# Attention output projection: from the three-term fp32r split to a direct fp32 matmul, with its buffers, semaphores, weight load and item schedule

A Trainium2 kernel in raw Bass, reviewed for correctness before it was run.

## The reference

~~~python
import numpy as np
import jax
import jax.numpy as jnp
def _softmax(x, axis=-1):
    return jax.nn.softmax(x, axis=axis)
def _gelu(x):
    return jax.nn.gelu(x, approximate=True)
def _silu(x):
    return jax.nn.silu(x)
def _sigmoid(x):
    return jax.nn.sigmoid(x)
def _layernorm(x, axis=-1, eps=1e-05):
    m = jnp.mean(x, axis=axis, keepdims=True)
    v = jnp.var(x, axis=axis, keepdims=True)
    return (x - m) / jnp.sqrt(v + eps)
def _scatter_add(tgt, idx, src, axis=0):
    return tgt.at[idx].add(src)
def _segment_sum(src, seg, n):
    return jax.ops.segment_sum(src, seg, n)
kernel_name = 'mk_prb_d1_jaxref_r4_5bc7a8'
def setup_inputs(seed: int=0):
    np.random.seed(seed)
    _w = jnp.asarray
    def _L0_attn_setup():
        import jax, jax.numpy as jnp
        import numpy as np
        D_MODEL = 256
        N_HEADS = 16
        D_HEAD = D_MODEL // N_HEADS
        WIN = 64
        NEG_INF = -1e+30
        def _band_mask(nb: int):
            ti = jnp.arange(WIN)[:, None]
            tj = jnp.arange(2 * WIN)[None, :]
            base = (tj >= ti + 1) & (tj <= ti + WIN)
            first = base & (tj >= WIN)
            rest = jnp.broadcast_to(base, (nb - 1, WIN, 2 * WIN))
            return jnp.concatenate([first[None], rest], axis=0)
        key = jax.random.key(seed)
        k1, k2, k3 = jax.random.split(key, 3)
        B, L = (4, 1024)
        x = jax.random.normal(k1, (B, L, D_MODEL), dtype=jnp.float32)
        w_qkv = jax.random.normal(k2, (D_MODEL, 3 * D_MODEL), dtype=jnp.float32) * (1.0 / np.sqrt(D_MODEL))
        w_out = jax.random.normal(k3, (D_MODEL, D_MODEL), dtype=jnp.float32) * (1.0 / np.sqrt(D_MODEL))
        return {'x': x, 'w_qkv': w_qkv, 'w_out': w_out}
    _L0_attn_in = _L0_attn_setup()
    def _L0_ffn_setup():
        import jax, jax.numpy as jnp
        import numpy as np
        E = 8
        K = 2
        CAP_FACTOR = 1.0
        key = jax.random.key(seed)
        k0, k1, k2, k3 = jax.random.split(key, 4)
        B, S, M, H = (4, 512, 256, 1024)
        x = jax.random.normal(k0, (B, S, M), jnp.float32)
        wg = jax.random.normal(k1, (M, E), jnp.float32) * 0.02
        w1 = jax.random.normal(k2, (E, M, H), jnp.float32) * 0.02
        b1 = jnp.zeros((E, H), jnp.float32)
        w2 = jax.random.normal(k3, (E, H, M), jnp.float32) * 0.02
        b2 = jnp.zeros((E, M), jnp.float32)
        return {'x': x, 'wg': wg, 'w1': w1, 'b1': b1, 'w2': w2, 'b2': b2}
    _L0_ffn_in = _L0_ffn_setup()
    _d = {'L0_attn_x': _L0_attn_in['x'], 'L0_attn_w_qkv': _L0_attn_in['w_qkv'], 'L0_attn_w_out': _L0_attn_in['w_out'], 'L0_ffn_wg': _L0_ffn_in['wg'], 'L0_ffn_w1': _L0_ffn_in['w1'], 'L0_ffn_b1': _L0_ffn_in['b1'], 'L0_ffn_w2': _L0_ffn_in['w2'], 'L0_ffn_b2': _L0_ffn_in['b2']}
    _x0 = _d['L0_attn_x']
    _d['L0_attn_x'] = jax.random.normal(jax.random.fold_in(jax.random.key(seed), 1), (4, 1024, 256), dtype=_x0.dtype)
    del _x0
    return _d
def reference(L0_attn_x, L0_attn_w_qkv, L0_attn_w_out, L0_ffn_wg, L0_ffn_w1, L0_ffn_b1, L0_ffn_w2, L0_ffn_b2):
    def _L0_attn_ref(x, w_qkv, w_out):
        import jax, jax.numpy as jnp
        import numpy as np
        D_MODEL = 256
        N_HEADS = 16
        D_HEAD = D_MODEL // N_HEADS
        WIN = 64
        NEG_INF = -1e+30
        def _band_mask(nb: int):
            ti = jnp.arange(WIN)[:, None]
            tj = jnp.arange(2 * WIN)[None, :]
            base = (tj >= ti + 1) & (tj <= ti + WIN)
            first = base & (tj >= WIN)
            rest = jnp.broadcast_to(base, (nb - 1, WIN, 2 * WIN))
            return jnp.concatenate([first[None], rest], axis=0)
        B, L, D = x.shape
        nb = L // WIN
        qkv = (x @ w_qkv).reshape(B, L, 3, N_HEADS, D_HEAD)
        q, k, v = (qkv[:, :, 0], qkv[:, :, 1], qkv[:, :, 2])
        def to_blocks(t):
            return t.transpose(0, 2, 1, 3).reshape(B, N_HEADS, nb, WIN, D_HEAD)
        qb, kb, vb = (to_blocks(q), to_blocks(k), to_blocks(v))
        zero_blk = jnp.zeros_like(kb[:, :, :1])
        k_kv = jnp.concatenate([jnp.concatenate([zero_blk, kb[:, :, :-1]], axis=2), kb], axis=3)
        v_kv = jnp.concatenate([jnp.concatenate([zero_blk, vb[:, :, :-1]], axis=2), vb], axis=3)
        scale = 1.0 / np.sqrt(D_HEAD)
        scores = jnp.einsum('bhnqd,bhnkd->bhnqk', qb, k_kv) * scale
        scores = jnp.where(_band_mask(nb), scores, NEG_INF)
        attn = jax.nn.softmax(scores, axis=-1)
        ob = jnp.einsum('bhnqk,bhnkd->bhnqd', attn, v_kv)
        out = ob.reshape(B, N_HEADS, L, D_HEAD).transpose(0, 2, 1, 3).reshape(B, L, D)
        return out @ w_out
    def _L0_ffn_ref(x, wg, w1, b1, w2, b2):
        import jax, jax.numpy as jnp
        import numpy as np
        E = 8
        K = 2
        CAP_FACTOR = 1.0
        B, S, M = x.shape
        N = B * S
        capacity = int(CAP_FACTOR * K * N // E)
        xt = x.reshape(N, M)
        logits = xt @ wg
        scores = jax.nn.softmax(logits, axis=-1)
        topv, topi = jax.lax.top_k(scores, K)
        topv = topv / jnp.sum(topv, axis=-1, keepdims=True)
        masks = jax.nn.one_hot(topi.T, E, dtype=jnp.int32)
        flat = masks.reshape(K * N, E)
        locs = jnp.cumsum(flat, axis=0) - 1
        pos = jnp.sum(locs * flat, axis=-1).reshape(K, N).T
        valid = pos < capacity
        gate = topv * valid.astype(topv.dtype)
        pos_c = jnp.where(valid, pos, 0)
        xk = xt[:, None, :] * valid[..., None].astype(xt.dtype)
        disp = jnp.zeros((E, capacity, M), xt.dtype)
        disp = disp.at[topi, pos_c].add(xk)
        h = jax.nn.relu(jnp.einsum('ecm,emh->ech', disp, w1) + b1[:, None, :])
        y = jnp.einsum('ech,ehm->ecm', h, w2) + b2[:, None, :]
        out = jnp.sum(gate[..., None] * y[topi, pos_c], axis=1)
        return out.reshape(B, S, M)
    x = L0_attn_x
    xn = _layernorm(x, axis=-1)
    x = x + _L0_attn_ref(xn, L0_attn_w_qkv, L0_attn_w_out) + _L0_ffn_ref(xn, L0_ffn_wg, L0_ffn_w1, L0_ffn_b1, L0_ffn_w2, L0_ffn_b2)
    return x
_drawn_inputs = setup_inputs
def setup_inputs(seed=0):
    import zlib
    import numpy as np
    out = dict(_drawn_inputs(seed))
    spreads = {'L0_ffn_b1': (0.0, 0.1), 'L0_ffn_b2': (0.0, 0.1)}
    factors = {}
    for name, (base, spread) in spreads.items():
        noise = np.random.default_rng([zlib.crc32(name.encode()), seed]).standard_normal(out[name].shape)
        drawn = base * np.exp(spread * noise) if base else spread * noise
        out[name] = jnp.asarray(drawn.astype(out[name].dtype))
    for name, factor in factors.items():
        out[name] = (out[name] * factor).astype(out[name].dtype)
    return out
~~~

## The kernel before

This version passed the check below.

Parts that the change does not touch are left out, as marked.

~~~python
import concourse.bass as bass
from concourse import mybir
from contextlib import ExitStack
fp32 = mybir.dt.float32
fp32r = mybir.dt.float32r
bf16 = mybir.dt.bfloat16
u32 = mybir.dt.uint32
i32 = mybir.dt.int32
ALU = mybir.AluOpType
ACT = mybir.ActivationFunctionType
AX = mybir.AxisListType
P = 128
B, L, D = 4, 1024, 256
N = B * L
KD = D // P
NT = N // P
E, K, H = 8, 2, 1024
CAP = K * N // E
HC = H // P
ST = CAP // P
HALF = CAP // 2
NH, DH, WIN = 16, 16, 64
VP = 3 * DH
VW = NH // 2 * VP
NB = L // WIN
NEG = -1e30
EPS = 1e-5
BIG = 3e38
# ... lines 29 to 45 left out
def norm_phase(nc, m, x, xn_dram, wg, b1, w_qkv, w_out, w1):
    G, C = 4, 4
    TURNS = NT // (G * C)
    ctx = ExitStack()
    with ctx:
        sb = lambda n, s, d: ctx.enter_context(nc.sbuf_tensor(n, s, d))
        sem = lambda n: ctx.enter_context(nc.semaphore(n))
        ps = lambda n: ctx.enter_context(nc.psum_tensor(n, [P, 512], fp32))
# ... lines 54 to 62 left out
        WARM = 20
        PAIRS = TURNS * C // 2
        ROOTS_AT = (1, 3, 4)
        ON_DVE = [((0,), (0, 1))] * (PAIRS - 1) + [((0, 1, 2), (0, 1, 2))]
        ON_ACT = [((1, 2), (2,))] * (PAIRS - 1) + [((), (3,))]
        ON_POOL = [((3,), (3,))] * (PAIRS - 1) + [((3,), ())]
# ... lines 69 to 88 left out
        TD = KD * C
        def normalise(eng, n, tiles):
            i, c = n // C, n % C
            for j in tiles:
                eng.tensor_scalar(xnb[c][:, i * G + j, :], xin[c][:, i * G + j, :], mean[:, n, j:j + 1], rstd[:, n, j:j + 1],
                                  ALU.subtract, ALU.mult).then_inc(norm_done[c], 1)
        @block.sync
        def _(sp):
            for i in range(TURNS):
                for c in range(C):
                    t = (i * C + c) * G
                    sp.dma_start(xin[c][:, i * G:(i + 1) * G, :], xv[:, t:t + G, :]).then_inc(x_in[i * C + c], 16)
            sp.dma_start(m.raw_qkv[:, :, :], w_qkv.rearrange("(k p) n -> p k n", p=P)).then_inc(weights_in, 16)
            sp.dma_start(m.raw_out[:, :, :], w_out.rearrange("(k p) n -> p k n", p=P)).then_inc(weights_in, 16)
            sp.dma_start(m.raw1[:, :, :], w1[0].rearrange("(k p) h -> p k h", p=P)).then_inc(weights_in, 16)
            for i in range(TURNS):
                for c in range(C):
                    sp.wait_ge(norm_done[c], G * (i + 1))
                    t = (i * C + c) * G
                    sp.dma_start(xnv[:, t:t + G, :], xnb[c][:, i * G:(i + 1) * G, :]).then_inc(xn_out, 16)
            sp.wait_ge(weights_in, 48)
            sp.wait_ge(xn_out, 16 * TURNS * C)
        @block.gpsimd
        def _(pool):
# ... lines 113 to 129 left out
            for q in range(PAIRS):
                pool.wait_ge(rstd_done, q + 1)
                for h in range(2):
                    normalise(pool, 2 * q + h, ON_POOL[q][h])
            pool.wait_ge(weights_in, 48)
            pool.tensor_copy(m.wqkv_h[:, :, :], m.raw_qkv[:, :, :]).then_inc(w_high, 1)
            pool.wait_ge(xT_done, 4 + KD)
# ... lines 137 to 189 left out
        def _(act):
# ... lines 191 to 212 left out
            def logits_in(i):
                act.wait_ge(l_done, i + 1)
                act.activation(m.logits[:, i * C * G:(i + 1) * C * G, :].rearrange("p (c j) e -> p j c e", c=C),
                               psX[:, :].rearrange("p (j c r) -> p j c r", j=G, c=C)[:, :, :, 0:E],
                               ACT.Copy).then_inc(l_copied, 1)
            roots(0)
            for n in range(TURNS * C):
# ... lines 220 to 226 left out
                for k in range(KD):
                    act.wait_ge(t_done, (i + 1) * TD + c * KD + k + 1)
                    act.activation(xT[:, T_OF(n), k, :], psT[c % 2 * 2 + k][:, :], ACT.Copy).then_inc(xT_done, 1)
                if c == 1 and i:
                    logits_in(i - 1)
# ... lines 232 to 234 left out
        def _(pe):
# ... lines 236 to 242 left out
            for i in range(TURNS):
                for c in range(C):
                    pe.wait_ge(norm_done[c], G * (i + 1))
                    pe.wait_ge(xT_done, i * TD + KD * (c + 1))
                    for k in range(KD):
                        for j in range(G):
                            last = pe.transpose(psT[c % 2 * 2 + k][:, j * P:(j + 1) * P],
                                                xnb[c][:, i * G + j, k * P:(k + 1) * P], m.eye[:, :])
                        last.then_inc(t_done, 1)
                pe.wait_ge(xT_done, 4 + (i + 1) * TD)
                pe.wait_ge(lT_copied, i + 1)
                for k in range(KD):
                    for c in range(C):
                        last = pe.matmul(psL[32 * c:32 * c + E, :], wgs[:, k, :], xT[:, T_OF(i * C + c), k, :],
                                         start=(k == 0), stop=(k == KD - 1))
                last.then_inc(lT_done, 1)
                pe.wait_ge(lT_copied, i + 2)
                pe.wait_ge(l_copied, i + 1)
                for j in range(G):
                    last = pe.transpose(psX[:, j * P:(j + 1) * P], lT[:, j * P:(j + 1) * P], m.eye[:, :])
                last.then_inc(l_done, 1)
            pe.wait_ge(w_in, 16)
            pe.transpose(psB[:, 0:E * HC], raw_b1[:, :], m.eye[0:E * HC, 0:E * HC]).then_inc(b1_t, 1)
def route_phase(nc, m, xn_dram, w2, b2):
    C = K * NT
    ctx = ExitStack()
    with ctx:
        sb = lambda n, s, d: ctx.enter_context(nc.sbuf_tensor(n, s, d))
        sem = lambda n: ctx.enter_context(nc.semaphore(n))
        ps = lambda n: ctx.enter_context(nc.psum_tensor(n, [P, 512], fp32))
# ... lines 273 to 292 left out
        R = 16
# ... lines 294 to 297 left out
        BY_DVE, BY_POOL, BY_ACT = slice(0, 4), range(4, 7), range(7, R)
        tabp = sb("r_tabp", [P, E * ST], fp32)
        KEYS = KD * len(m.early_k)
        K_DVE = (5, 7)
        kst = sb("r_kst", [P, KEYS, L // 2], fp32)
        pre_ps, tot_ps, tab_ps = ps("r_pre"), ps("r_tot"), ps("r_tab")
        UT, UL = L // 2 // P, L // 2
# ... lines 305 to 311 left out
        sh_done = sem("r_sh_done")
        ex_done = sem("r_ex_done")
        oh_done = sem("r_oh_done")
        sums_done = sem("r_sums")
        hot_a, hot_b, hot_tile, hot_place = (sem(f"r_hot_{n}") for n in ("a", "b", "tile", "place"))
        late_in = sem("r_late_in")
        hot_used, wout_high = sem("r_hot_used"), sem("r_wout_high")
        pads = sem("r_pads")
        tab_done = sem("r_tab_done")
        block = ctx.enter_context(nc.Block())
        CONSTS = 7
        assert C // R == UT
        along = lambda t, g, rs: t[:, g * R + rs.start:g * R + rs.stop].unsqueeze(2)\
# ... lines 325 to 329 left out
        def _(sp):
# ... lines 331 to 337 left out
            for n in range(4):
                keys_out(n)
            sp.wait_ge(item_free, 2 * 2 + UT)
            sp.wait_ge(pads, 1)
            sp.dma_start(m.vs0[0:WIN, 1:UT, :], m.va0[WIN:P, 0:UT - 1, :]).then_inc(m.shift_in, 16)
            sp.dma_start(m.vs0[WIN:P, :, :], m.va0[0:WIN, :, :]).then_inc(m.shift_in, 16)
            for n in range(4, KEYS):
                keys_out(n)
        @block.gpsimd
        def _(pool):
# ... lines 348 to 362 left out
            for g in range(C // R):
                pool.wait_ge(hot_a, g + 1)
                if g >= 2:
                    pool.wait_ge(hot_used, g - 1)
                for r in BY_POOL:
                    ins = pool.tensor_scalar(ohV[:, g % 2, r, 0, :], ohA[:, g % 2, r, :], float((g * R + r) % NT), 0.0,
# ... lines 369 to 375 left out
        @block.scalar
        def _(act):
            act.wait_ge(consts, 2)
            act.activation(warm[:, :], iota_p[:, :], ACT.Exp, scale=0.0)
            act.wait_ge(sh_done, 1)
            act.activation(ex[:, :, :], shifted[:, :, :], ACT.Exp).then_inc(ex_done, 1)
            act.activation(m.wout_h[:, :, :], m.raw_out[:, :, :], ACT.Copy).then_inc(wout_high, 1)
            def key_copy(n):
                act.wait_ge(k_done, n + 1)
                key_copied(act.activation(kst[:, n, :], psK[n % 3][:, :], ACT.Copy), n)
            key_copy(0)
            key_copy(1)
            for n in range(4):
# ... lines 389 to 399 left out
            for g in range(C // R):
                act.wait_ge(hot_a, g + 1)
                if g >= 2:
                    act.wait_ge(hot_used, g - 1)
                for r in BY_ACT:
                    act.activation(ohV[:, g % 2, r, 0, :], ohA[:, g % 2, r, :], ACT.Copy, scale=float((g * R + r) % NT))
# ... lines 406 to 408 left out
                act.activation(value_cols(m.va0[:, g, :]),
                               psA[g % 2][:, 0:D].rearrange("p (h s d) -> p h s d", s=2, d=DH), ACT.Copy).then_inc(item_free, 1)
            for n in range(4, KEYS):
                if n not in K_DVE:
                    key_copy(n)
        @block.tensor
        def _(pe):
# ... lines 416 to 448 left out
            for g in range(C // R):
                if g + 1 < C // R:
                    values(g + 1)
                for part in (hot_b, hot_tile, hot_place):
                    pe.wait_ge(part, g + 1)
                for r in range(R):
                    last = pe.matmul(tab_ps[:, 0:2 * E * ST], ohB[:, g % 2, :, r],
                                     ohV[:, g % 2, r, :, :].rearrange("p a c -> p (a c)"), start=False, stop=False)
                last.then_inc(hot_used, 1)
                if g < KD:
                    keys(4, (g,))
# ... lines 460 to 463 left out
        def _(dve):
# ... lines 465 to 508 left out
            for g in range(C // R):
                if g >= 2:
                    dve.wait_ge(hot_used, g - 1)
                dve.tensor_tensor(ohA[:, g % 2, :, :], iota_a[:, :].unsqueeze(1).broadcast_to([P, R, E * ST]),
                                  along(abf[:, 0, :], g, slice(0, R)), ALU.is_equal).then_inc(hot_a, 1)
# ... lines 514 to 517 left out
            link(dve.tensor_scalar(valid[:, :], pos[:, :], float(CAP), None, ALU.is_lt))
            dve.tensor_tensor(m.gates[:, :], topv[:, :, :].rearrange("p k t -> p (k t)"), valid[:, :], ALU.mult)
            link(dve.tensor_tensor(kept[:, :], pos[:, :], valid[:, :], ALU.mult))
            link(dve.scalar_tensor_tensor(base[:, :], eid8[:, :, :].rearrange("p k t -> p (k t)"), float(CAP), kept[:, :],
                                          ALU.mult, ALU.add))
            link(dve.tensor_scalar(m.slots[:, :], base[:, :], float(E * CAP), None, ALU.add))
            dve.wait_ge(wout_high, 1)
            dve.tensor_tensor(m.wout_l[:, :, :], m.raw_out[:, :, :], m.wout_h[:, :, :].bitcast(fp32), ALU.subtract)
            dve.wait_ge(tab_done, 1)
            link(dve.tensor_copy(tabp[:, :], tab_ps[:, E * ST:2 * E * ST]))
            dve.scalar_tensor_tensor(m.token_of[:, :], tab_ps[:, 0:E * ST], float(P), tabp[:, :], ALU.mult, ALU.add)\
                .then_inc(m.tokens, 1)
            for n in K_DVE:
                dve.wait_ge(k_done, n + 1)
                key_copied(dve.tensor_copy(kst[:, n, :], psK[n % 3][:, :]), n)
def moe_phase(nc, m, xn_dram, w1, w2, y_dram):
    YR, FR = len(m.y_out), 4
    ctx = ExitStack()
    with ctx:
        sb = lambda n, s, d: ctx.enter_context(nc.sbuf_tensor(n, s, d))
        sem = lambda n: ctx.enter_context(nc.semaphore(n))
        ps = lambda n: ctx.enter_context(nc.psum_tensor(n, [P, 512], fp32))
# ... lines 540 to 560 left out
        U = 2 * HC
        TG = 2 * KD
        EARLY = {3: 0, 5: 1}
        LATE = {3: 2, 5: 3}
# ... lines 565 to 573 left out
        def _(sp):
            sp.sem_inc(raw1_in, 16)
            sp.sem_inc(raw2_in, 16)
            def body(e, last):
                if last:
                    ut = L // 2 // P
# ... lines 580 to 623 left out
        def _(act):
            def w1_high(e):
                act.wait_ge(raw1_in, (e + 1) * 16)
                act.activation(w1h[:, :, :], raw1[:, :, :], ACT.Copy).then_inc(w1h_done, 1)
            def x_high(e, groups):
                for g in groups:
                    act.wait_ge(t_done, e * TG + g + 1)
# ... lines 631 to 651 left out
        def _(dve):
            def w1_low(e):
                dve.wait_ge(w1h_done, e + 1)
                dve.tensor_tensor(w1l[:, :, :], raw1[:, :, :], w1h[:, :, :].bitcast(fp32), ALU.subtract)\
                    .then_inc(w1l_done, 1)
            def x_low(e, groups):
                for g in groups:
                    k, half = g % KD, g // KD
# ... lines 660 to 674 left out
            dve.wait_ge(m.k_out, 16 * KD * len(m.early_k))
            def body(e, last):
                for u in range(U):
                    dve.wait_ge(hh_done, e * U + u + 1)
                    dve.tensor_tensor(hl[:, u // HC, u % HC, :], hf[:, u % FR, :],
                                      hh[:, u // HC, u % HC, :].bitcast(fp32), ALU.subtract).then_inc(hl_done, 1)
                    if u in LATE:
                        x_low(e, (LATE[u],))
# ... lines 683 to 690 left out
        def _(pe):
            def transposes(e, groups):
                for g in groups:
                    k, half = g % KD, g // KD
                    pe.wait_ge(xl_done, e * TG + g + 1)
                    for j in range(ST // 2):
                        if k == 0:
                            pe.wait_ge(xg_in[half * ST // 2 + j], (e + 1) * 16)
                        last = pe.transpose(psT[g % 2][:, j * P:(j + 1) * P],
                                            xg[half * ST // 2 + j][:, k * P:(k + 1) * P], m.eye[:, :])
                    last.then_inc(t_done, 1)
            pe.sem_inc(xl_done, 2)
            pe.sem_inc(y_done, ST)
            for j in range(ST // 2):
                pe.wait_ge(xg_in[j], 16)
                for k in range(KD):
                    last = pe.transpose(psT[k][:, j * P:(j + 1) * P], xg[j][:, k * P:(k + 1) * P], m.eye[:, :])
                    if j == ST // 2 - 1:
                        last.then_inc(t_done, 1)
            def body(e, last):
                pe.wait_ge(w1h_done, e + 1)
                pe.wait_ge(w1l_done, e + 1)
                for u in range(U):
# ... lines 714 to 718 left out
                    split_products(pe, psF[u % 4][:, :],
                                   [(w1h[:, k, c * P:(c + 1) * P], w1l[:, k, c * P:(c + 1) * P],
                                     xh[:, k, cols], xl[:, k, cols]) for k in range(KD)]).then_inc(f_done, 1)
                    if u in LATE:
                        transposes(e, (LATE[u],))
# ... lines 724 to 736 left out
def attention_phase(nc, m, x, xn_dram, y_dram, out):
    UT = L // 2 // P
    UL = UT * P
    UB = UL // WIN
    BLK = 4
    STEPS = NH // 2 * UB // BLK
    UNITS = B * 2
    ALL = UNITS * STEPS
    GRP = 4
    GROUPS = ALL // GRP
    LAST_U, LAST_G = UNITS - 1, GROUPS - 1
    LAG_I, LAG_Q, LAG_RS, LAG_T, LAG_C, LAG_V, LAG_M, LAG_H = 1, 2, 2, 3, 4, 5, 8, 9
    LAG_YS, LAG_YA, LAST = 5, 6, 10
    ITEMS = [("x", 0), ("x", 1), ("q", 0), ("k", 0), ("q", 1), ("k", 1)] + \
        [("v", t) for t in range(UT)] + [("o", t) for t in range(UT)]
    NI = len(ITEMS)
    V_FIRST = 2 + 2 * KD
    O_FIRST = V_FIRST + UT
    PRO = NI - UT
    PARTS = {"x": UT, "q": 3 * KD, "k": 3 * KD, "o": 3 * KD, "v": 3 * KD}
    COST = {"x": 0.5, "q": 1, "k": 1, "o": 0.5, "v": 0.5}
    def plan(kinds, share):
        parts_at, done_at = [[] for _ in range(STEPS)], [[] for _ in range(STEPS)]
        at, spent = 0, 0
        for i, (kind, _) in enumerate(ITEMS):
            if kind not in kinds:
                continue
            for part in range(PARTS[kind]):
                while at < STEPS - 1 and spent >= sum(share[:at + 1]) - 1e-6:
                    at += 1
                parts_at[at].append((i, part))
                spent += COST[kind]
            done_at[at].append(i)
        return parts_at, done_at
    PLANS = (plan("xqkvo", [4, 0, 4, 4, 4, 4, 4, 4] + [3] * 8),
             plan("xqvo", [4, 0, 3, 3, 3, 3, 3, 3] + [3, 2, 2, 2, 2, 2, 2, 3]))
    def plan_of(w):
        return PLANS[1 if w + 1 >= m.early_k[0] else 0]
    def present(w, i):
        if ITEMS[i][0] == "k" and w + 1 in m.early_k:
            return False
        return 0 < w if ITEMS[i][0] == "o" else w < UNITS - 1
# ... lines 779 to 787 left out
    PR, PTR, YG = 8, 8, 4
    ctx = ExitStack()
    with ctx:
        sb = lambda n, s, d: ctx.enter_context(nc.sbuf_tensor(n, s, d))
        sem = lambda n: ctx.enter_context(nc.semaphore(n))
        ps = lambda n: ctx.enter_context(nc.psum_tensor(n, [P, 512], fp32))
# ... lines 794 to 805 left out
        rsum = sb("a_rsum", [P, 2 * GRP * BLK], fp32)
        rrow = [sb(f"a_rrow{i}", [P, 2 * GRP * BLK], fp32) for i in range(2)]
        rall = [sb(f"a_rall{i}", [P, BLK * WIN], fp32) for i in range(2)]
        wide = sb("a_wide", [P, BLK, P], fp32)
        fold = sb("a_fold", [P, WIN], fp32)
        pT = sb("a_pT", [P, PTR, BLK, P], fp32)
        of = sb("a_o", [P, 2, BLK * WIN], fp32)
        oTh = [sb(f"a_oTh{u}", [P, KD, UL], fp32r) for u in range(2)]
        oTl = [sb(f"a_oTl{u}", [P, KD, UL], fp32r) for u in range(2)]
        res = [sb(f"a_res{u}", [P, UT, D], fp32) for u in range(2)]
        yg = [sb(f"a_yg{i}", [P, D], fp32) for i in range(YG)]
        psA = [ps("a_psA0"), ps("a_psA1")]
        psS = [ps(f"a_psS{i}") for i in range(3)]
        bank_of = (0, 1, 0, 2)
        psR = psS[1][:, 0:BLK * WIN]
# ... lines 821 to 831 left out
        rr_in, rall_in = two("a_rr_in"), two("a_rall_in")
        t_done, pT_done = sem("a_t_done"), sem("a_pT_done")
        q_done = sem("a_q_done")
        zeroed, fold_done, wide_done, wide_out, pT_last, rall_last = (sem(f"a_{n}") for n in
            ("zeroed", "fold", "wide", "wide_out", "pT_last", "rall_last"))
        pv_done = sem("a_pv_done")
        o_full, o_high, o_low = (sem(f"a_o_{n}") for n in ("full", "high", "low"))
        res_in, res_out = two("a_res_in"), two("a_res_out")
        yg_in = [sem(f"a_yg_in{i}") for i in range(YG)]
        scaled, acc = sem("a_scaled"), sem("a_acc")
        rr_dram = nc.dram_tensor("recip_scratch", (2, 2 * GRP, BLK * WIN), fp32, kind="Internal").ap()
        xnv = xn_dram.rearrange("(t p) d -> p t d", p=P)
        xv = x.rearrange("b (t p) d -> p (b t) d", p=P)
        ov = out.rearrange("b (t p) d -> p (b t) d", p=P)
        block = ctx.enter_context(nc.Block())
        def lagged(t, lag):
            return t - lag if 0 <= t - lag < ALL else None
        def group_at(t, lag):
            g = lagged(t, lag)
            return g // GRP if g is not None and g % GRP == GRP - 1 else None
        def ended(t, lag=LAG_I):
            g = lagged(t, lag)
            return [] if g is None else \
                [(g // STEPS, i) + ITEMS[i] for i in plan_of(g // STEPS)[1][g % STEPS] if present(g // STEPS, i)]
        def o_cols(parts, n):
            w, i = n // (STEPS // GRP), n % (STEPS // GRP)
            return parts[w % 2][:, i % 2, (i // 2) * BLK * WIN:(i // 2 + 1) * BLK * WIN]
        @block.sync
        def _(sp):
            sp.sem_inc(xn_in, 32)
            sp.sem_inc(shift_in, 16)
            sp.wait_ge(m.k_out, 16 * KD * len(m.early_k))
            sp.dma_start(res[0][:, :, :], xv[:, 0:UT, :]).then_inc(res_in[0], 16)
            sp.dma_start(res[1][:, :, :], xv[:, UT:2 * UT, :]).then_inc(res_in[1], 16)
            def spread(n):
                r = n % 2
# ... lines 868 to 875 left out
                if n >= 2:
                    sp.wait_ge(o_full, n - 1)
                sp.dma_start(rall[r][:, :], rr_dram[r].unsqueeze(1).broadcast_to([2 * GRP, DH, BLK * WIN]))\
                    .then_inc(rall_in[r], 16)
            def shifts(u):
                sp.dma_start(vs[u][0:WIN, 0:1, :], va[1 - u][WIN:P, UT - 1:UT, :]).then_inc(shift_in, 16)
                sp.dma_start(vs[u][0:WIN, 1:UT, :], va[u][WIN:P, 0:UT - 1, :]).then_inc(shift_in, 16)
                sp.dma_start(vs[u][WIN:P, :, :], va[u][0:WIN, :, :]).then_inc(shift_in, 16)
            def freed(w, last_two):
                for i in last_two:
                    sp.wait_ge(item_free[bank_for[w, i]], count[w, i] + 1)
            def store(w):
                freed(w + 1, (NI - 2, NI - 1))
                sp.dma_start(ov[:, w * UT:(w + 1) * UT, :], res[w % 2][:, :, :]).then_inc(res_out[w % 2], 16)
            for w in range(UNITS):
                u, first, last = w % 2, w == 0, w == UNITS - 1
                if not last:
                    if not first:
                        sp.wait_ge(s_done, w * STEPS + GRP)
                    sp.dma_start(kT[1 - u][:, :, 0:WIN], kT[u][:, :, UL:UL + WIN]).then_inc(halo_in, 16)
                    if w + 1 in m.early_k:
                        n = m.early_k.index(w + 1) * KD
# ... lines 898 to 901 left out
                if w < UNITS - 2:
                    sp.wait_ge(item_done[1], count[w, 1] + 1)
                    sp.dma_start(xnr[:, :, :], xnv[:, (w + 2) * UT:(w + 3) * UT, :]).then_inc(xn_in, 16)
                if not first:
                    spread(4 * w - 1)
                if w > 1:
                    sp.wait_ge(res_out[u], 16 * (w // 2))
                    sp.dma_start(res[u][:, :, :], xv[:, w * UT:(w + 1) * UT, :]).then_inc(res_in[u], 16)
                spread(4 * w)
                spread(4 * w + 1)
# ... lines 912 to 918 left out
            for i in range(O_FIRST, NI):
                j = ITEMS[i][1]
                sp.wait_ge(item_free[bank_for[UNITS, i]], count[UNITS, i] + 1)
                sp.dma_start(ov[:, LAST_U * UT + j:LAST_U * UT + j + 1, :], res[LAST_U % 2][:, j:j + 1, :])\
                    .then_inc(res_out[LAST_U % 2], 16)
            for u in range(2):
                sp.wait_ge(res_out[u], 16 * (B - 1 + (UT if u == LAST_U % 2 else 1)))
        @block.gpsimd
        def _(pool):
# ... lines 928 to 934 left out
            for t in range(ALL + LAST):
# ... lines 936 to 963 left out
                        pool.wait_ge(item_free[bank_for[w, i]], count[w, i] + 1)
                        for s in range(2):
                            ins = pool.tensor_scalar(qz[(w + 1) % 2][:, j, :, s, :],
                                                     qp[:, j, :].rearrange("p (n t) -> p n t", n=UB),
                                                     parity[:, s:s + 1], 0.0, ALU.mult, ALU.add)
                        ins.then_inc(q_done, 1)
                n = group_at(t, LAG_H)
                if n is not None:
                    pool.wait_ge(o_full, n + 1)
                    pool.tensor_copy(o_cols(oTh, n), of[:, n % 2, :]).then_inc(o_high, 1)
                    pool.wait_ge(o_high, n + 1)
                    pool.tensor_tensor(o_cols(oTl, n), of[:, n % 2, :], o_cols(oTh, n).bitcast(fp32), ALU.subtract)\
                        .then_inc(o_low, 1)
        @block.scalar
        def _(act):
            for i in range(2):
                act.sem_inc(item_free[i], PRO // 2)
            act.sem_inc(x_high, KD)
            def read_item(w, i, kind, j):
# ... lines 983 to 985 left out
                if kind == "v" and j == 0:
                    act.wait_ge(shift_in, 48 * (w + 1))
                    if w > 0:
                        act.wait_ge(pv_done, w * (STEPS // GRP))
                act.wait_ge(item_done[bank], count[w, i] + 1)
                if kind == "x":
                    act.activation(xTh[:, j, :], psA[bank][:, :], ACT.Copy).then_inc(x_high, 1)
                elif kind == "q":
                    if w > 0:
                        act.wait_ge(q_done, KD * (w - 1) + j + 1)
                    act.activation(qp[:, j, :], psA[bank][:, :], ACT.Copy).then_inc(item_free[bank], 1)
                else:
                    act.activation(value_cols(va[u][:, j, :]), psA[bank][:, 0:D].rearrange("p (h s d) -> p h s d", s=2, d=DH),
                                   ACT.Copy).then_inc(item_free[bank], 1)
            for t in range(ALL):
                for w, i, kind, j in ended(t):
# ... lines 1002 to 1009 left out
            act.wait_ge(t_done, g + 1)
            act.activation(pT[:, g % PTR, :, :].rearrange("p c q -> p (c q)"), psP[g % 2][:, :], ACT.Copy).then_inc(pT_last, 1)
            act.wait_ge(o_full, LAST_G - 1)
            act.wait_ge(wide_out, 1)
            act.activation(rall[LAST_G % 2][:, :], psR[:, :], ACT.Copy).then_inc(rall_last, 1)
        @block.vector
        def _(dve):
            def add_out(w, i, j):
                u, bank = (w - 1) % 2, bank_for[w, i]
                if j == 0:
                    dve.wait_ge(acc, w * K * UT)
                dve.wait_ge(item_done[bank], count[w, i] + 1)
                dve.tensor_tensor(res[u][:, j, :], res[u][:, j, :], psA[bank][:, 0:D], ALU.add)\
                    .then_inc(item_free[bank], 1)
            def read_item(w, i, kind, j):
# ... lines 1025 to 1029 left out
                elif kind == "k":
                    dve.wait_ge(item_done[bank], count[w, i] + 1)
                    dve.tensor_copy(kT[u][:, j, WIN:WIN + UL], psA[bank][:, :]).then_inc(item_free[bank], 1)
                elif kind == "o":
                    add_out(w, i, j)
# ... lines 1035 to 1043 left out
            def multiply(n):
                dve.wait_ge(pv_done, n + 1)
                if n == LAST_G:
                    dve.wait_ge(rall_last, 1)
                else:
                    dve.wait_ge(rall_in[n % 2], 16 * (n // 2 + 1))
                if n >= 2:
                    dve.wait_ge(o_low, n - 1)
                dve.tensor_tensor(of[:, n % 2, :], psO[:, 0:BLK * WIN], rall[n % 2][:, :], ALU.mult).then_inc(o_full, 1)
            def reciprocals(n):
                half = n % 2
                if n == 0:
                    dve.wait_ge(rsum_done, 1)
                dve.wait_ge(exp_done, (n + 1) * GRP * BLK)
                dve.reciprocal(rsum[:, half * GRP * BLK:(half + 1) * GRP * BLK].rearrange("p (c j) -> p c j", j=BLK),
                               sums[:, half * GRP:(half + 1) * GRP, :]).then_inc(rsum_done, 1)
                dve.wait_ge(rsum_done, n + 2)
            def copy(g):
# ... lines 1062 to 1083 left out
            for s in range(2):
                rows = slice(s * WIN, (s + 1) * WIN)
                each = rsum[rows, LAST_G % 2 * GRP * BLK:(LAST_G % 2 + 1) * GRP * BLK].rearrange("p (c j) -> p j c", j=BLK)
                dve.tensor_copy(wide[rows, :, :].rearrange("p j (c s d) -> p j c s d", s=2, d=DH)[:, :, :, s, :],
                                each.unsqueeze(3).broadcast_to([WIN, BLK, GRP, DH])).then_inc(wide_done, 1)
            copy(ALL - 3)
            multiply(LAST_G - 1)
# ... lines 1091 to 1099 left out
        def _(pe):
            def product(w, i, parts, groups=None):
# ... lines 1102 to 1105 left out
                    pe.wait_ge(item_free[bank], n)
                if begins and kind == "x":
                    pe.wait_ge(xn_in, 16 * (w + 2))
                if begins and kind == "q" and j == 0:
                    pe.wait_ge(item_free[1 - bank], n)
                if kind == "o" and (groups or begins and j % (UT // 2) == 0):
                    pe.wait_ge(o_low, groups or (w - 1) * (STEPS // GRP) + 2 * (j // (UT // 2) + 1))
                out_ps = psA[bank]
                tile = slice(j * P, (j + 1) * P)
                for part in parts:
                    if kind == "x":
                        last = pe.transpose(out_ps[:, part * P:(part + 1) * P], xnr[:, part, j * P:(j + 1) * P],
                                            m.eye[:, :])
# ... lines 1119 to 1123 left out
                    xT = lambda low: xTl if low else xTh
                    if kind in "qk":
                        args = out_ps[:, :], wqkv(low_l), xT(low_r)[:, k, :]
                    elif kind == "v":
                        args = out_ps[:, 0:D], xT(low_l)[:, k, tile], wqkv(low_r)
                    else:
                        args = out_ps[:, 0:D], (oTl if low_l else oTh)[(w - 1) % 2][:, k, tile], \
                            (m.wout_l if low_r else m.wout_h)[:, k, cols]
                    last = pe.matmul(*args, start=part == 0, stop=part == 3 * KD - 1)
                if parts[-1] == PARTS[kind] - 1:
                    last.then_inc(item_done[bank], 1)
            for i in range(2):
                pe.sem_inc(item_done[i], PRO // 2)
            def scores(t):
                w, u, s = t // STEPS, t // STEPS % 2, t % STEPS
# ... lines 1139 to 1170 left out
            def values(n):
# ... lines 1172 to 1175 left out
                if n == LAST_G:
                    pe.wait_ge(pT_last, 1)
                pe.wait_ge(pT_done, (n + 1) * GRP - (1 if n == LAST_G else 0))
                if n > 0:
                    pe.wait_ge(o_full, n)
                for j in range(BLK):
                    blk = half * BLK + j
# ... lines 1183 to 1201 left out
                n = group_at(t, LAG_V)
                if n is not None:
                    values(n)
            turn(ALL - 3)
            values(LAST_G - 1)
            turn(ALL - 2)
            product(UNITS, O_FIRST, range(3 * KD))
            turn(ALL - 1)
            pe.wait_ge(fold_done, 1)
            pe.wait_ge(wide_done, 2)
            for j in range(BLK):
                ins = pe.matmul(psR[:, j * WIN:(j + 1) * WIN], wide[:, j, :], fold[:, :], start=True, stop=True)
            ins.then_inc(wide_out, 1)
            product(UNITS, O_FIRST + 1, range(3 * KD))
            values(LAST_G)
            for k in range(KD):
                for i in range(O_FIRST + UT // 2, NI):
                    product(UNITS, i, range(3 * k, 3 * k + 3), GROUPS - KD + 1 + k)
def build(nc, x, w_qkv, w_out, wg, w1, b1, w2, b2, out):
    ctx = ExitStack()
    with ctx:
        sb = lambda n, s, d: ctx.enter_context(nc.sbuf_tensor(n, s, d))
        xn_dram = nc.dram_tensor("xn_scratch", (N, D), fp32, kind="Internal").ap()
        y_dram = nc.dram_tensor("y_scratch", (E * CAP, D), fp32, kind="Internal").ap()
        m = Mem()
        Mem.passed = ctx.enter_context(nc.semaphore("waits_passed"))
        m.eye = sb("eye", [P, P], fp32)
        m.mask = sb("mask", [P, 2, 2 * WIN], fp32)
        m.logits = sb("logits", [P, NT, E], fp32)
        m.wqkv_h, m.wqkv_l = sb("wqkv_h", [P, KD, 3 * D], fp32r), sb("wqkv_l", [P, KD, 3 * D], fp32r)
        m.wout_h, m.wout_l = sb("wout_h", [P, KD, D], fp32r), sb("wout_l", [P, KD, D], fp32r)
        m.gates = sb("gates", [P, K * NT], fp32)
        m.slots = sb("slots", [P, K * NT], u32)
        m.token_of = sb("token_of", [P, E * ST], u32)
        m.yb = sb("y", [P, 4, D], fp32)
        m.y_out = [ctx.enter_context(nc.semaphore(f"y_out{i}")) for i in range(4)]
        tiles, tokens = L // 2 // P, L // 2
# ... lines 1239 to 1242 left out
        m.shift_in = ctx.enter_context(nc.semaphore("shift_in"))
        m.early_k = range(4, 2 * B)
        m.k_dram = nc.dram_tensor("k_scratch", (KD * len(m.early_k), P, tokens), fp32, kind="Internal").ap()
        m.k_out = ctx.enter_context(nc.semaphore("k_out"))
        with ExitStack() as inner:
            m.b1T = inner.enter_context(nc.sbuf_tensor("b1T", [P, E * HC], fp32))
            m.b2b = inner.enter_context(nc.sbuf_tensor("b2b", [P, E, D], fp32))
            m.raw1 = inner.enter_context(nc.sbuf_tensor("raw1", [P, KD, H], fp32))
            m.raw2 = inner.enter_context(nc.sbuf_tensor("raw2", [P, HC, D], fp32))
            m.w1h = inner.enter_context(nc.sbuf_tensor("w1h", [P, KD, H], fp32r))
            m.w1l = inner.enter_context(nc.sbuf_tensor("w1l", [P, KD, H], fp32r))
            m.xg = [inner.enter_context(nc.sbuf_tensor(f"xg{j}", [P, D], fp32)) for j in range(ST)]
            m.xg_in = [inner.enter_context(nc.semaphore(f"xg_in{j}")) for j in range(ST)]
            m.tokens = inner.enter_context(nc.semaphore("tokens"))
            with ExitStack() as early:
                m.raw_qkv = early.enter_context(nc.sbuf_tensor("raw_qkv", [P, KD, 3 * D], fp32))
                m.xTh0 = early.enter_context(nc.sbuf_tensor("xTh0", [P, KD, L // 2], fp32r))
                m.xTl0 = early.enter_context(nc.sbuf_tensor("xTl0", [P, KD, L // 2], fp32r))
                m.raw_out = early.enter_context(nc.sbuf_tensor("raw_out", [P, KD, D], fp32))
                m.xT = early.enter_context(nc.sbuf_tensor("xT", [P, 5, KD, tokens], fp32))
                m.xT_slot = lambda n: n if n <= 4 else n - 4
                norm_phase(nc, m, x, xn_dram, wg, b1, w_qkv, w_out, w1)
                route_phase(nc, m, xn_dram, w2, b2)
            moe_phase(nc, m, xn_dram, w1, w2, y_dram)
        attention_phase(nc, m, x, xn_dram, y_dram, out)
_INS = ['L0_attn_x', 'L0_attn_w_qkv', 'L0_attn_w_out', 'L0_ffn_wg', 'L0_ffn_w1', 'L0_ffn_b1', 'L0_ffn_w2',
        'L0_ffn_b2']
def kernel(**inputs):
# ... lines 1271 to 1276 left out
    for name in _INS:
        a = _np.ascontiguousarray(inputs[name])
        arrays[f"in_{name}"] = a
        args.append(nc.dram_tensor(f"in_{name}", a.shape, _mybir.dt.from_np(a.dtype), kind="ExternalInput").ap())
    o = nc.dram_tensor("out_0", (B, L, D), fp32, kind="ExternalOutput").ap()
# ... lines 1282 to 1285 left out
~~~

## The change

The output projection no longer splits its operands into high and low fp32r parts. Vector writes the normalised attention output straight into an fp32 `oT`, `w_out` is loaded once into a persistent fp32 `m.wout`, and each output tile takes `KD` fp32 matmuls instead of `3 * KD` fp32r ones. This removes the Pool copy and subtract, the staging buffer `of`, the semaphores `o_high`, `o_low` and `wout_high`, and several KiB of SBUF per partition. The item cost and the two step plans are reweighted for the slower matmul passes.

~~~diff
--- before.py
+++ after.py
@@ -98,9 +98,9 @@
                 for c in range(C):
                     t = (i * C + c) * G
                     sp.dma_start(xin[c][:, i * G:(i + 1) * G, :], xv[:, t:t + G, :]).then_inc(x_in[i * C + c], 16)
             sp.dma_start(m.raw_qkv[:, :, :], w_qkv.rearrange("(k p) n -> p k n", p=P)).then_inc(weights_in, 16)
-            sp.dma_start(m.raw_out[:, :, :], w_out.rearrange("(k p) n -> p k n", p=P)).then_inc(weights_in, 16)
+            sp.dma_start(m.wout[:, :, :], w_out.rearrange("(k p) n -> p k n", p=P)).then_inc(weights_in, 16)
             sp.dma_start(m.raw1[:, :, :], w1[0].rearrange("(k p) h -> p k h", p=P)).then_inc(weights_in, 16)
             for i in range(TURNS):
                 for c in range(C):
                     sp.wait_ge(norm_done[c], G * (i + 1))
@@ -314,9 +314,9 @@
         oh_done = sem("r_oh_done")
         sums_done = sem("r_sums")
         hot_a, hot_b, hot_tile, hot_place = (sem(f"r_hot_{n}") for n in ("a", "b", "tile", "place"))
         late_in = sem("r_late_in")
-        hot_used, wout_high = sem("r_hot_used"), sem("r_wout_high")
+        hot_used = sem("r_hot_used")
         pads = sem("r_pads")
         tab_done = sem("r_tab_done")
         block = ctx.enter_context(nc.Block())
         CONSTS = 7
@@ -378,9 +378,8 @@
             act.wait_ge(consts, 2)
             act.activation(warm[:, :], iota_p[:, :], ACT.Exp, scale=0.0)
             act.wait_ge(sh_done, 1)
             act.activation(ex[:, :, :], shifted[:, :, :], ACT.Exp).then_inc(ex_done, 1)
-            act.activation(m.wout_h[:, :, :], m.raw_out[:, :, :], ACT.Copy).then_inc(wout_high, 1)
             def key_copy(n):
                 act.wait_ge(k_done, n + 1)
                 key_copied(act.activation(kst[:, n, :], psK[n % 3][:, :], ACT.Copy), n)
             key_copy(0)
@@ -520,10 +519,8 @@
             link(dve.tensor_tensor(kept[:, :], pos[:, :], valid[:, :], ALU.mult))
             link(dve.scalar_tensor_tensor(base[:, :], eid8[:, :, :].rearrange("p k t -> p (k t)"), float(CAP), kept[:, :],
                                           ALU.mult, ALU.add))
             link(dve.tensor_scalar(m.slots[:, :], base[:, :], float(E * CAP), None, ALU.add))
-            dve.wait_ge(wout_high, 1)
-            dve.tensor_tensor(m.wout_l[:, :, :], m.raw_out[:, :, :], m.wout_h[:, :, :].bitcast(fp32), ALU.subtract)
             dve.wait_ge(tab_done, 1)
             link(dve.tensor_copy(tabp[:, :], tab_ps[:, E * ST:2 * E * ST]))
             dve.scalar_tensor_tensor(m.token_of[:, :], tab_ps[:, 0:E * ST], float(P), tabp[:, :], ALU.mult, ALU.add)\
                 .then_inc(m.tokens, 1)
@@ -744,18 +741,18 @@
     ALL = UNITS * STEPS
     GRP = 4
     GROUPS = ALL // GRP
     LAST_U, LAST_G = UNITS - 1, GROUPS - 1
-    LAG_I, LAG_Q, LAG_RS, LAG_T, LAG_C, LAG_V, LAG_M, LAG_H = 1, 2, 2, 3, 4, 5, 8, 9
+    LAG_I, LAG_Q, LAG_RS, LAG_T, LAG_C, LAG_V, LAG_M = 1, 2, 2, 3, 4, 5, 8
     LAG_YS, LAG_YA, LAST = 5, 6, 10
     ITEMS = [("x", 0), ("x", 1), ("q", 0), ("k", 0), ("q", 1), ("k", 1)] + \
         [("v", t) for t in range(UT)] + [("o", t) for t in range(UT)]
     NI = len(ITEMS)
     V_FIRST = 2 + 2 * KD
     O_FIRST = V_FIRST + UT
     PRO = NI - UT
-    PARTS = {"x": UT, "q": 3 * KD, "k": 3 * KD, "o": 3 * KD, "v": 3 * KD}
-    COST = {"x": 0.5, "q": 1, "k": 1, "o": 0.5, "v": 0.5}
+    PARTS = {"x": UT, "q": 3 * KD, "k": 3 * KD, "o": KD, "v": 3 * KD}
+    COST = {"x": 0.5, "q": 1, "k": 1, "o": 2, "v": 0.5}
     def plan(kinds, share):
         parts_at, done_at = [[] for _ in range(STEPS)], [[] for _ in range(STEPS)]
         at, spent = 0, 0
         for i, (kind, _) in enumerate(ITEMS):
@@ -767,10 +764,10 @@
                 parts_at[at].append((i, part))
                 spent += COST[kind]
             done_at[at].append(i)
         return parts_at, done_at
-    PLANS = (plan("xqkvo", [4, 0, 4, 4, 4, 4, 4, 4] + [3] * 8),
-             plan("xqvo", [4, 0, 3, 3, 3, 3, 3, 3] + [3, 2, 2, 2, 2, 2, 2, 3]))
+    PLANS = (plan("xqkvo", [4, 0, 4, 4, 4, 4, 4, 4] + [3, 4, 3, 4, 3, 4, 3, 4]),
+             plan("xqvo", [4, 0, 3, 3, 3, 3, 3, 3] + [3, 3, 2, 3, 2, 3, 3, 3]))
     def plan_of(w):
         return PLANS[1 if w + 1 >= m.early_k[0] else 0]
     def present(w, i):
         if ITEMS[i][0] == "k" and w + 1 in m.early_k:
@@ -808,11 +805,9 @@
         rall = [sb(f"a_rall{i}", [P, BLK * WIN], fp32) for i in range(2)]
         wide = sb("a_wide", [P, BLK, P], fp32)
         fold = sb("a_fold", [P, WIN], fp32)
         pT = sb("a_pT", [P, PTR, BLK, P], fp32)
-        of = sb("a_o", [P, 2, BLK * WIN], fp32)
-        oTh = [sb(f"a_oTh{u}", [P, KD, UL], fp32r) for u in range(2)]
-        oTl = [sb(f"a_oTl{u}", [P, KD, UL], fp32r) for u in range(2)]
+        oT = [sb(f"a_oT{u}", [P, KD, UL], fp32) for u in range(2)]
         res = [sb(f"a_res{u}", [P, UT, D], fp32) for u in range(2)]
         yg = [sb(f"a_yg{i}", [P, D], fp32) for i in range(YG)]
         psA = [ps("a_psA0"), ps("a_psA1")]
         psS = [ps(f"a_psS{i}") for i in range(3)]
@@ -834,9 +829,9 @@
         q_done = sem("a_q_done")
         zeroed, fold_done, wide_done, wide_out, pT_last, rall_last = (sem(f"a_{n}") for n in
             ("zeroed", "fold", "wide", "wide_out", "pT_last", "rall_last"))
         pv_done = sem("a_pv_done")
-        o_full, o_high, o_low = (sem(f"a_o_{n}") for n in ("full", "high", "low"))
+        o_full = sem("a_o_full")
         res_in, res_out = two("a_res_in"), two("a_res_out")
         yg_in = [sem(f"a_yg_in{i}") for i in range(YG)]
         scaled, acc = sem("a_scaled"), sem("a_acc")
         rr_dram = nc.dram_tensor("recip_scratch", (2, 2 * GRP, BLK * WIN), fp32, kind="Internal").ap()
@@ -966,15 +961,8 @@
                             ins = pool.tensor_scalar(qz[(w + 1) % 2][:, j, :, s, :],
                                                      qp[:, j, :].rearrange("p (n t) -> p n t", n=UB),
                                                      parity[:, s:s + 1], 0.0, ALU.mult, ALU.add)
                         ins.then_inc(q_done, 1)
-                n = group_at(t, LAG_H)
-                if n is not None:
-                    pool.wait_ge(o_full, n + 1)
-                    pool.tensor_copy(o_cols(oTh, n), of[:, n % 2, :]).then_inc(o_high, 1)
-                    pool.wait_ge(o_high, n + 1)
-                    pool.tensor_tensor(o_cols(oTl, n), of[:, n % 2, :], o_cols(oTh, n).bitcast(fp32), ALU.subtract)\
-                        .then_inc(o_low, 1)
         @block.scalar
         def _(act):
             for i in range(2):
                 act.sem_inc(item_free[i], PRO // 2)
@@ -1046,11 +1034,9 @@
                 if n == LAST_G:
                     dve.wait_ge(rall_last, 1)
                 else:
                     dve.wait_ge(rall_in[n % 2], 16 * (n // 2 + 1))
-                if n >= 2:
-                    dve.wait_ge(o_low, n - 1)
-                dve.tensor_tensor(of[:, n % 2, :], psO[:, 0:BLK * WIN], rall[n % 2][:, :], ALU.mult).then_inc(o_full, 1)
+                dve.tensor_tensor(o_cols(oT, n), psO[:, 0:BLK * WIN], rall[n % 2][:, :], ALU.mult).then_inc(o_full, 1)
             def reciprocals(n):
                 half = n % 2
                 if n == 0:
                     dve.wait_ge(rsum_done, 1)
@@ -1108,9 +1094,9 @@
                     pe.wait_ge(xn_in, 16 * (w + 2))
                 if begins and kind == "q" and j == 0:
                     pe.wait_ge(item_free[1 - bank], n)
                 if kind == "o" and (groups or begins and j % (UT // 2) == 0):
-                    pe.wait_ge(o_low, groups or (w - 1) * (STEPS // GRP) + 2 * (j // (UT // 2) + 1))
+                    pe.wait_ge(o_full, groups or (w - 1) * (STEPS // GRP) + 2 * (j // (UT // 2) + 1))
                 out_ps = psA[bank]
                 tile = slice(j * P, (j + 1) * P)
                 for part in parts:
                     if kind == "x":
@@ -1126,11 +1112,11 @@
                         args = out_ps[:, :], wqkv(low_l), xT(low_r)[:, k, :]
                     elif kind == "v":
                         args = out_ps[:, 0:D], xT(low_l)[:, k, tile], wqkv(low_r)
                     else:
-                        args = out_ps[:, 0:D], (oTl if low_l else oTh)[(w - 1) % 2][:, k, tile], \
-                            (m.wout_l if low_r else m.wout_h)[:, k, cols]
-                    last = pe.matmul(*args, start=part == 0, stop=part == 3 * KD - 1)
+                        k = part
+                        args = out_ps[:, 0:D], oT[(w - 1) % 2][:, k, tile], m.wout[:, k, cols]
+                    last = pe.matmul(*args, start=part == 0, stop=part == PARTS[kind] - 1)
                 if parts[-1] == PARTS[kind] - 1:
                     last.then_inc(item_done[bank], 1)
             for i in range(2):
                 pe.sem_inc(item_done[i], PRO // 2)
@@ -1204,20 +1190,20 @@
                     values(n)
             turn(ALL - 3)
             values(LAST_G - 1)
             turn(ALL - 2)
-            product(UNITS, O_FIRST, range(3 * KD))
+            product(UNITS, O_FIRST, range(KD))
             turn(ALL - 1)
             pe.wait_ge(fold_done, 1)
             pe.wait_ge(wide_done, 2)
             for j in range(BLK):
                 ins = pe.matmul(psR[:, j * WIN:(j + 1) * WIN], wide[:, j, :], fold[:, :], start=True, stop=True)
             ins.then_inc(wide_out, 1)
-            product(UNITS, O_FIRST + 1, range(3 * KD))
+            product(UNITS, O_FIRST + 1, range(KD))
             values(LAST_G)
             for k in range(KD):
                 for i in range(O_FIRST + UT // 2, NI):
-                    product(UNITS, i, range(3 * k, 3 * k + 3), GROUPS - KD + 1 + k)
+                    product(UNITS, i, (k,), GROUPS - KD + 1 + k)
 def build(nc, x, w_qkv, w_out, wg, w1, b1, w2, b2, out):
     ctx = ExitStack()
     with ctx:
         sb = lambda n, s, d: ctx.enter_context(nc.sbuf_tensor(n, s, d))
@@ -1228,9 +1214,9 @@
         m.eye = sb("eye", [P, P], fp32)
         m.mask = sb("mask", [P, 2, 2 * WIN], fp32)
         m.logits = sb("logits", [P, NT, E], fp32)
         m.wqkv_h, m.wqkv_l = sb("wqkv_h", [P, KD, 3 * D], fp32r), sb("wqkv_l", [P, KD, 3 * D], fp32r)
-        m.wout_h, m.wout_l = sb("wout_h", [P, KD, D], fp32r), sb("wout_l", [P, KD, D], fp32r)
+        m.wout = sb("wout", [P, KD, D], fp32)
         m.gates = sb("gates", [P, K * NT], fp32)
         m.slots = sb("slots", [P, K * NT], u32)
         m.token_of = sb("token_of", [P, E * ST], u32)
         m.yb = sb("y", [P, 4, D], fp32)
@@ -1257,9 +1243,8 @@
             with ExitStack() as early:
                 m.raw_qkv = early.enter_context(nc.sbuf_tensor("raw_qkv", [P, KD, 3 * D], fp32))
                 m.xTh0 = early.enter_context(nc.sbuf_tensor("xTh0", [P, KD, L // 2], fp32r))
                 m.xTl0 = early.enter_context(nc.sbuf_tensor("xTl0", [P, KD, L // 2], fp32r))
-                m.raw_out = early.enter_context(nc.sbuf_tensor("raw_out", [P, KD, D], fp32))
                 m.xT = early.enter_context(nc.sbuf_tensor("xT", [P, 5, KD, tokens], fp32))
                 m.xT_slot = lambda n: n if n <= 4 else n - 4
                 norm_phase(nc, m, x, xn_dram, wg, b1, w_qkv, w_out, w1)
                 route_phase(nc, m, xn_dram, w2, b2)
~~~

## The check

The check is the build for the chip, then a run in the instruction-level simulator with its race detector on. The run must end, and the outputs must be finite and agree with the reference within bounds. The ways it can end:

A. it passes
B. a data race: two accesses to the same memory (SBUF, PSUM or DRAM) that nothing orders, a PSUM bank conflict among them
C. a semaphore race: a wait that different increments can meet, or an increment or clear that is not ordered with a wait and can change what the wait sees
D. deadlock or hang: instructions wait on each other for ever, whether the build finds the cycle, the simulator stops, or the run times out
E. NaN or inf turns up in an output or on the way
F. wrong values: finite, but they differ from the reference by more than the check allows
G. a read of memory that was never written or still holds another tile's data, or an access out of bounds
H. the build refuses the kernel: no space, an operand or instruction that the hardware rules do not allow, or a check of the builder such as low-precision accumulation
I. the chip stops the program with an error

## The review, before the run

**`oT`, read after write.** Vector writes `o_cols(oT, n)` and increments `o_full`; PE reads it in the "o" items. With STEPS=16 and GRP=4 a unit has four groups, and group i fills k=i%2, half i//2. Tiles j=0,1 need groups 0 and 1, and the wait is 4(w-1)+2. Tiles j=2,3 need all four, and the wait is 4(w-1)+4. In the tail, `GROUPS - KD + 1 + k` gives 31 for k=0 (group 30) and 32 for k=1 (group 31). All match.

**`oT`, write after read.** The `o_low` throttle on `multiply` guarded only `of`, which is gone. Unit w rewrites `oT[w%2]`, last read by "o" products during unit w-1. `multiply(n)` waits `pv_done` n+1. PE issues `values(4w)` at turn 16w+8, after all those products, and PE completes in order. The old Pool writes used this same edge through `o_full`. Safe.

**`psO` and `rall`.** `values` still waits `o_full` n. The broadcast DMA still waits `o_full` n-1. Neither changes.

**Plan sums.** "o" now costs 4·2·2=16. Plan 0 needs 4+12+12+12+16=56, and its shares sum to 28+28. Plan 1 needs 44, and its shares sum to 22+22. Nothing is dropped.

**Plan 0 steps.** v0 is at 8, v1 at 9, v2 at 9–10, v3 at 10–11, o0 at 11–12, o1 at 12–13, o2 at 13–14, o3 at 15. Assuming the banks alternate, v2 begins at turn 9 and needs v0 read by Scalar at turn 9. Scalar handles `ended(t)` at the head of its turn, and its turn 8 needs only PE turn 8 or earlier.

o2 begins at turn 13 and needs o0 added by Vector at turn 13. That turn also holds `reciprocals`, which waits only for exps through step 11. The previous schedule already had this same-turn Vector dependency: x1 at step 0 needs o3 from the step before. No cycle found.

**Plan 1 steps.** v3 ends at 9, o0 is at 10–11, o1 at 11–12, o2 at 13–14, o3 at 14–15. The last group of the previous unit is multiplied at step 7, well before o2 begins.

**Accumulation.** `start=part == 0` and `stop=part == PARTS[kind] - 1` fit two parts, also for the tail's `(k,)`, where o2 and o3 are open together in separate banks. `item_done` still fires once per item, at part KD-1. "v" and "q" keep 3*KD.

**`m.wout`.** It is one of the three DMAs under `weights_in`; SP and Pool wait for 48 in the norm phase. It is allocated for the whole kernel, so nothing overlays it. First use is in attention unit 1.

**Dtypes and numerics.** Both matmul operands are fp32 and the output is 256 fp32 columns in one bank. The Vector multiply has one PSUM input and one SBUF input. Full fp32 should be no worse than the dropped-term split.

**Lost side ordering.** Pool no longer waits on Vector through `o_full`, and Vector and PE no longer wait on Pool through `o_low`. The visible cross-engine users have their own semaphores: `q_done`, `item_free`, `acc`.

**SBUF space.** Usage falls in every phase affected.

**Least trusted: `kst` under the MoE buffers.** Its DMAs outlive the route phase, and removing `raw_out` lowers `kst` by 2 KiB relative to the MoE tensors if allocation is a stack. The MoE guard visible here is Vector's `dve.wait_ge(m.k_out, ...)` before it writes `hl`. Sliding into late `hh` slots should be harmless, because `hf` is a four-slot ring and Scalar must follow `hl_done`. Sliding into a buffer filled in the prologue would be a race. The declarations are not shown, so this cannot be fully closed. A hidden leftover use of a removed name is the other small risk.

Chances: A 81%, B 7%, C 2%, D 4%, E 1%, F 2%, G 1%, H 2%, I 0%.

Forecast: A.

## The result

The version passed the check. It also gave the right result on a Trainium2 chip.

## Why

The version passed the simulator check and gave the right result on a Trainium2 chip. The slips named below were not run.

**`oT`, read after write.** Vector's `multiply(n)` writes `o_cols(oT, n)` and increments `o_full` once per group. PE waits for `groups or (w - 1) * (STEPS // GRP) + 2 * (j // (UT // 2) + 1)`. With four groups per unit, that is 4(w-1)+2 for j=0 and 4(w-1)+4 for j=2.
- `o_cols` puts groups 0 and 1 of a unit in the first half of the columns for k=0 and k=1. Groups 2 and 3 fill the second half. Each wait therefore covers both k slices of the tiles behind it.
- The tail asks for 31 for k=0 and 32 for k=1, which are groups 30 and 31.
- In the tail's k=1 products, a count one lower would leave group 31's slice unordered with the matmul. The other "o" waits ask for no more than the `pe.wait_ge(o_full, n)` of an earlier `values` call on PE, if each step's products are issued in the turn of that step.

**`oT`, write after read.** The dropped wait on `o_low` protected only `of`. The buffer pair `oT` is protected by `dve.wait_ge(pv_done, n + 1)`.
- Old content of `oT[w % 2]` is read by products of unit w-1, which end by turn 16w-1.
- `LAG_V` = 5 places `values(4w)` at turn 16w+8, later in PE's order, and its completion allows the overwrite.
- The two buffers matter. The "o" products of unit w run at steps 10 to 15, while `values(4w)` is at step 8. With one buffer, `multiply(4w)` could overwrite columns still to be read.

**`psO` and `rall`.** The users of `o_full` that guard these are unchanged: `pe.wait_ge(o_full, n)` in `values`, `sp.wait_ge(o_full, n - 1)` before the broadcast, and `act.wait_ge(o_full, LAST_G - 1)` at the end. Only `multiply` increments it in the printed code.

**Parts and accumulation.** `PARTS["o"]` is `KD`, `k = part` picks the slice, and `stop` follows `PARTS[kind] - 1`.
- The tail's former `range(3 * k, 3 * k + 3)` shows that three parts used to share one k. Keeping that mapping with two parts would have multiplied slice 0 twice and given wrong values.
- Keeping six parts with `k = part` would have indexed past `KD`.

**Schedule.** "o" costs 16 in all. The needs are 56 and 44, and the shares add up to the same sums.
- In plan 0, v2 now begins at step 9. If the banks alternate, it needs v0 read by Scalar in turn 9. `for w, i, kind, j in ended(t):` stands at the head of Scalar's turn.
- Likewise o2 begins at step 13 and needs o0 added by Vector in turn 13.
- The run ended, so neither dependency closes a cycle.

**Weight load.** `m.wout` takes the place of `m.raw_out` in the same DMA under `weights_in`, so the total stays 48 and `sp.wait_ge(weights_in, 48)` is still met. `m.wout` is allocated in the outermost scope, so it stays reserved through attention. Left in the `early` scope, its space would have been released before its first reader.

**Numerics.** Direct fp32 operands met the bounds on the inputs run. How far the error moved against the split is not shown.

**Not settled.** `kst` sits 2 KiB lower relative to the MoE buffers if allocation is a stack. The pass shows no race there, but which buffers now overlap is not shown. The bank table and part of the turn order are left out. No timing is shown, so any gain or loss in speed is open.

## On a chip

The check counts a PSUM bank conflict as a race and reported none, but one that it missed would matter on the chip: the Trainium skill's "PSUM — Partial Sum Buffer" says that the hardware neither arbitrates nor stalls there and that colliding reads return wrong data. The correct result reported from the chip is evidence against such a collision here, though it does not show how much timing margin remains.

## The review in hindsight

The forecast was right. The step that decided it was the one on `oT` write after read: the review saw that the removed wait "guarded only `of`, which is gone" and then found the edge that orders the new writer, `pv_done` from a `values` call placed after the old readers in PE's order. The wait counts and the plan sums were worked out in numbers and hold when recomputed.

Two steps rested on assumptions that it stated or left implicit. "Assuming the banks alternate" carries the argument about the plan 0 steps, and "its turn 8 needs only PE turn 8 or earlier" was asserted without a line. The run agrees with both but proves neither on its own. The concern over `kst` was marked as not closed, and the race detector reported nothing there.

## What to carry to other kernels

When a staging buffer and its semaphore are removed, list every wait on that semaphore and ask which memory each one protected; then find the edge that orders the new writer against the last reader of the destination, counted in turns. When an item's number of parts changes, recheck together the slice index, the start and stop flags, the place of the completion increment, and every explicit part range in the tail. Sum the schedule's costs against its shares again, and look for dependencies that have moved into the same turn.
